# A change to a kernel

A Trainium2 kernel in Tile for eight cores. Each change is traced through the code before it is run; then its result is given, and at the end why.

## The inputs

From the reference program:

~~~python
kernel_name = 'mk_xattn_seq_d1_seqx_r4_59fe81'
~~~

The reference program's inputs, by name, type and shape, before any split over the cores:

~~~text
x: bfloat16 [2, 1024, 256]
ctx_1024: bfloat16 [2, 77, 256]
L0_xattn_Wq_s: bfloat16 [16, 256, 16]
L0_xattn_bq_s: bfloat16 [16, 16]
L0_xattn_Wk_s: bfloat16 [16, 256, 16]
L0_xattn_bk_s: bfloat16 [16, 16]
L0_xattn_Wv_s: bfloat16 [16, 256, 16]
L0_xattn_bv_s: bfloat16 [16, 16]
L0_xattn_W1: bfloat16 [256, 256]
L0_xattn_b1: bfloat16 [256]
L0_xattn_g1: bfloat16 [256]
L0_xattn_be1: bfloat16 [256]
L0_xattn_Wq_c: bfloat16 [16, 256, 16]
L0_xattn_bq_c: bfloat16 [16, 16]
L0_xattn_Wk_c: bfloat16 [16, 256, 16]
L0_xattn_bk_c: bfloat16 [16, 16]
L0_xattn_Wv_c: bfloat16 [16, 256, 16]
L0_xattn_bv_c: bfloat16 [16, 16]
L0_xattn_W2: bfloat16 [256, 256]
L0_xattn_b2: bfloat16 [256]
L0_xattn_g2: bfloat16 [256]
L0_xattn_be2: bfloat16 [256]
L0_xattn_g3: bfloat16 [256]
L0_xattn_be3: bfloat16 [256]
L0_xattn_Wf1: bfloat16 [256, 1024]
L0_xattn_bf1: bfloat16 [1024]
L0_xattn_Wf2: bfloat16 [1024, 256]
L0_xattn_bf2: bfloat16 [256]
~~~

## The kernel

This version passes the check below. Lines that stand in the diff are not repeated here, as marked.

~~~python
# ... lines 1 to 7 stand in the diff
ACT = mybir.ActivationFunctionType
EPS = 1e-5
NEG = -1.0e30
PRE = "L0_xattn_"
def input_shard_spec():
    return {
        "x": ("core_a", None, None),
        "ctx_1024": ("core_a", None, None),
    }
def kernel(tc, ins, outs):
    nc = tc.nc
    A = lambda t: t[tuple(slice(None) for _ in t.shape)]
    I = lambda n: A(ins[PRE + n])
    x, ctx, out = A(ins["x"]), A(ins["ctx_1024"]), A(outs[0])
    with (
        tc.sbuf_pool(name="const", bufs=1) as cp,
        tc.sbuf_pool(name="work", bufs=2) as wp,
        tc.psum_pool(name="psc", bufs=2) as psc,
        tc.psum_pool(name="pmm", bufs=4) as pmm,
        tc.manual_schedule(),
# ... lines 28 to 33 stand in the diff
            t = T([128, 16, 2, 16], BF, name)
# ... lines 35 to 42 stand in the diff
            if eng is nc.scalar:
                eng.copy(dst, src)
            else:
                eng.tensor_copy(out=dst, in_=src)
            return r
        def vload(eng, vec, i, nm):
            ap = I(nm)
            flat = ap.flatten() if len(ap.shape) > 1 else ap
            eng.dma_start(out=vec[i:i + 1, :], in_=flat.rearrange("(a n) -> a n", a=1))
        vec_a = T([3, 256], BF, "vec_a")
        nc.sync.dma_start(out=xs[:, 0:2, :], in_=xv[:, 0:2, :])
# ... lines 54 to 68 stand in the diff
        nc.vector.memset(eps_t[:], EPS)
        hmb = T([128, 8], BF, "hmb")
        nc.gpsimd.memset(hmb[:], 1.0)
        nc.gpsimd.affine_select(out=hmb[:], in_=hmb[:], pattern=[[-16, 8]], compare_op=ALU.is_ge,
                                fill=0.0, base=0, channel_multiplier=1)
        nc.gpsimd.affine_select(out=hmb[:], in_=hmb[:], pattern=[[16, 8]], compare_op=ALU.is_ge,
# ... lines 75 to 95 stand in the diff
            vc = T([128, 4, 16], F32, name)
            nc.vector.tensor_copy(out=vc[:, :, 0:k], in_=vp[:, :, 0:k])
            return vc
        def rstd_of(var, k):
            rs = wp.tile([128, 4], F32, name="rs", tag="rs")
            lv = wp.tile([128, 4], F32, name="lv", tag="lv")
            nc.scalar.activation(lv[:, 0:k], var, ACT.Ln, bias=eps_t[:])
            nc.scalar.activation(rs[:, 0:k], lv[:, 0:k], ACT.Exp, scale=-0.5)
            return rs
        xnT = T([128, 2, 1024], BF, "xnT")
        zall = T([128, 8, 256], BF, "zall")
        def stats2(i0):
            st = wp.tile([128, 2, 6], F32, name="st1", tag="st1")
            mv = wp.tile([128, 2, 2], F32, name="mv1", tag="mv1")
            for i in range(2):
# ... lines 111 to 171 stand in the diff
            sc = psc.tile([128, 2, 512], F32, name="sc", tag="sc")
            for b in range(2):
                nc.tensor.matmul(sc[:, b, 0:4 * w], lhsT=kT[:, hg, kb * 128:(kb + 1) * 128],
                                 rhs=QZ[c][hg][:, 4 * b:4 * b + 4, 128 - w:128], start=True, stop=True)
            if kd >= 0:
                for b in range(2):
                    nc.tensor.matmul(sc[:, b, 0:4 * w].rearrange("p (h w) -> p h w", h=4)[:, :, 0:32], lhsT=ident[:],
                                     rhs=mk[:].rearrange("p (a i) -> p a i", a=1).to_broadcast([128, 4, 32]),
# ... lines 180 to 431 stand in the diff
~~~

## The check

Each version is built for the chip and then run in the instruction-level simulator with its race detector on. The run must end, and the outputs must be finite and agree with the reference within bounds. A version can fail by a data race, a semaphore race, a deadlock, NaN or inf, wrong values, a read of memory that it has not written, or a refusal by the build. The simulator fills memory that was never written with NaN and refuses most reads of bytes that still belong to an earlier tile. Tile gives a tile its slot at its first write; tiles of one tag take their slots in the order in which the code first writes them, while other ready work may be reordered; a deadlock over slots is found when the kernel is built. The race detector takes semaphore waits and drains, with what follows from them, as order. Queue order serves between TensorE's matmuls and transposes, except in the row-tile case below; on another engine it does not order a compute instruction's write after an earlier compute instruction's read, whatever the distance. It also counts as data races, when nothing orders them, two engines on one PSUM bank and 32-partition quadrant, reads included; two matmuls from different row tiles of one tiling mode into one bank and quadrant; and two Pool instructions in which different Q7 cores both read or both write the same 16 partitions, the cores being counted from each operand's start partition. A wait on an engine's compute instruction covers its earlier compute instructions. Most reads of SBUF or PSUM bytes last written under another tensor's name are refused, padding included.

## Change 1, to the kernel above

~~~diff
--- before.py
+++ after.py
@@ -1,7 +1,8 @@
 import concourse.bass as bass
 import concourse.tile as tile
 from concourse import mybir
-from concourse.kernels.custom_comms.mesh import tile_mesh_allgather_device
+from concourse.libnrt import PhysicalAddress, get_dma_mask_from_physical, logical_to_physical_core_id
+from concourse.kernels.custom_comms.operand import DstId, remote_transfer
 BF = mybir.dt.bfloat16
 F32 = mybir.dt.float32
 ALU = mybir.AluOpType
@@ -28,6 +29,8 @@
     ):
         def T(shape, dt, name):
             return cp.tile(shape, dt, name=name)
+        def P(shape, dt, name):
+            return pmm.tile(shape, dt, name=name, tag="mm")
         xs = T([128, 8, 256], BF, "xs")
         xv = x[0].rearrange("(n p) c -> p n c", p=128)
         def wload_h(eng, name, nm):
@@ -35,8 +38,6 @@
             eng.dma_start(out=t[:].rearrange("p h n d -> p h (n d)"),
                           in_=I(nm).rearrange("h (p n) d -> p h (n d)", n=2))
             return t
-        def hcols(t, n, h0, h1):
-            return t[:, h0:h1, n, :]
         def wsplit(eng, t, name):
             r = T([128, 2, 256], BF, name)
             dst, src = r[:].rearrange("p n (h d) -> p n h d", h=16), t[:].rearrange("p h n d -> p n h d")
@@ -54,15 +55,28 @@
         nc.scalar.dma_start(out=xs[:, 2:4, :], in_=xv[:, 2:4, :])
         wk = wload_h(nc.sync, "wk", "Wk_s")
         wq = wload_h(nc.scalar, "wq", "Wq_s")
-        nc.scalar.add_instruction(mybir.InstLoadActFuncSet(name=nc.get_next_instruction_name(), act_func_set_id=6, engine=mybir.EngineType.Activation))
+        nc.scalar.add_instruction(mybir.InstLoadActFuncSet(
+            name=nc.get_next_instruction_name(), act_func_set_id=6, engine=mybir.EngineType.Activation))
         vload(nc.sync, vec_a, 0, "g1")
-        vload(nc.sync, vec_a, 1, "be1")
         nc.sync.dma_start(out=xs[:, 4:8, :], in_=xv[:, 4:8, :])
         wv = wload_h(nc.sync, "wv", "Wv_s")
         ct = T([128, 256], BF, "ct")
         nc.sync.dma_start(out=ct[0:77, :], in_=ctx[0])
         wkc = wload_h(nc.sync, "wkc", "Wk_c")
         wvc = wload_h(nc.sync, "wvc", "Wv_c")
+        vec_b = T([7, 256], BF, "vec_b")
+        for i, nm in enumerate(("bv_s", "bq_c", "bv_c", "g2", "be2", "g3", "be3")):
+            vload(nc.sync, vec_b, i, nm)
+        def wload_n(name, nm, k, e):
+            t = T([128, k, e], BF, name)
+            nc.sync.dma_start(out=t[:], in_=I(nm).rearrange("(n p) e -> p n e", p=128))
+            return t
+        w1 = wload_n("w1", "W1", 2, 256)
+        wqc = wload_h(nc.sync, "wqc", "Wq_c")
+        w2 = wload_n("w2", "W2", 2, 256)
+        wf1 = T([128, 2, 1024], BF, "wf1")
+        nc.sync.dma_start(out=wf1[:], in_=I("Wf1").rearrange("(p n) e -> p n e", n=2))
+        wf2 = wload_n("wf2", "Wf2", 8, 256)
         ones = T([128, 512], BF, "ones")
         nc.vector.memset(ones[:], 1.0)
         eps_t = T([128, 1], F32, "eps")
@@ -75,21 +89,48 @@
                                 fill=0.0, base=15, channel_multiplier=-1)
         hm = T([128, 8, 128], BF, "hm")
         nc.vector.tensor_copy(out=hm[:], in_=hmb[:].rearrange("p (h a) -> p h a", a=1).to_broadcast([128, 8, 128]))
+        vload(nc.gpsimd, vec_a, 1, "be1")
         vload(nc.gpsimd, vec_a, 2, "bq_s")
         ident = T([128, 128], BF, "ident")
         nc.gpsimd.memset(ident[:], 1.0)
         nc.gpsimd.affine_select(out=ident[:], in_=ident[:], pattern=[[1, 128]], compare_op=ALU.is_equal,
                                 fill=0.0, base=0, channel_multiplier=-1)
+        wks = wsplit(nc.gpsimd, wk, "wks")
         pid_g = nc.gpsimd.partition_id()
+        pid_t = nc.tensor.partition_id()
+        mw = T([128, 132], BF, "mw")
+        nc.gpsimd.memset(mw[:], 0.0)
+        nc.gpsimd.affine_select(out=mw[:], in_=mw[:], pattern=[[1, 132]], compare_op=ALU.is_ge,
+                                fill=NEG, base=0, channel_multiplier=-1)
+        mk = T([128, 32], BF, "mk")
+        nc.gpsimd.tensor_copy(out=mk[:], in_=mw[:].rearrange("p (i f) -> p f i", f=4)[:, bass.ds(pid_g % 4, 1), 0:32].rearrange("p f i -> p (f i)"))
+        vaug = T([128, 8, 16, 17], BF, "vaug")
+        nc.gpsimd.memset(vaug[:, :, :, 16:17], 1.0)
+        PT = {(c, hg): T([128, 4 + 4 * c, 8, 128], BF, f"pt{c}{hg}") for c in range(2) for hg in range(2)}
+        def clear_pt(c):
+            for hg in range(2):
+                for kd in range(1, 4):
+                    nc.gpsimd.memset(PT[c, hg][:, 4 * c + kd, :, 0:32 * kd], 0.0)
+        clear_pt(0)
         xo = T([128, 2, 256], BF, "xo")
         xov = x[0].rearrange("(ch p f) c -> f p ch c", f=4, p=128)
         nc.gpsimd.dma_start(out=xo[:], in_=xov[bass.ds(pid_g % 4, 1)].rearrange("f p ch c -> (f p) ch c"))
-        pid_t = nc.tensor.partition_id()
-        warm = pmm.tile([128, 512], F32, name="warm", tag="mm")
-        for _ in range(9):
-            nc.tensor.matmul(warm[:], lhsT=ones[:, 0:128], rhs=ones[:], start=True, stop=True)
+        BOFF = {"b1": 0, "b2": 256, "bf2": 512, "bf1": 768}
+        bpad = T([128, 1792], BF, "bpad")
+        nc.gpsimd.memset(bpad[:], 0.0)
+        for nm, o in BOFF.items():
+            n = 1024 if nm == "bf1" else 256
+            nc.gpsimd.dma_start(out=bpad[0:1, o:o + n], in_=I(nm).rearrange("(a n) -> a n", a=1))
+        vcaug = T([128, 16, 17], BF, "vcaug")
+        nc.gpsimd.memset(vcaug[:, :, 16:17], 1.0)
+        wkcs = wsplit(nc.gpsimd, wkc, "wkcs")
+        clear_pt(1)
+        wqcs = wsplit(nc.gpsimd, wqc, "wqcs")
+        def keep_warm(t, k, n=512):
+            for _ in range(k):
+                nc.tensor.matmul(t[:, 0:n], lhsT=ones[:, 0:128], rhs=ones[:, 0:n], start=True, stop=True)
         def columns(vec, k, name):
-            vp = pmm.tile([128, 4, 16], BF, name="vp", tag="mm")
+            vp = P([128, 4, 16], BF, "vp")
             for n in range(2):
                 nc.tensor.transpose(vp[:, n, 0:k], vec[0:k, :].rearrange("r (p n) -> r n p", n=2)[:, n, :], ident[0:k, 0:k])
                 nc.tensor.transpose(vp[:, 2 + n, 0:k], vec[0:k, n * 128:(n + 1) * 128], ident[0:k, 0:k])
@@ -111,61 +152,62 @@
                 nc.vector.bn_stats(st[:, i, :], xs[:, i0 + i, :])
             for i in range(2):
                 nc.vector.bn_aggr(mv[:, i, :], st[:, i, :])
-            return mv, rstd_of(mv[:, :, 1], 2)
-        def z2(i0, mv, rs, engs):
+            return mv
+        def z2(i0, mv, rs):
             for i in range(2):
-                engs[i].tensor_scalar(out=zall[:, i0 + i, :], in0=xs[:, i0 + i, :], scalar1=mv[:, i, 0:1], scalar2=rs[:, i:i + 1],
-                                      op0=ALU.subtract, op1=ALU.mult)
-        def ztrans(half, first):
-            tp = pmm.tile([128, 2, 512], BF, name="tp", tag="mm")
+                nc.vector.tensor_scalar(out=zall[:, i0 + i, :], in0=xs[:, i0 + i, :], scalar1=mv[:, i, 0:1], scalar2=rs[:, i:i + 1],
+                                        op0=ALU.subtract, op1=ALU.mult)
+        def evac(eng, dst, src, scale=None, bias=None):
+            if eng is nc.scalar:
+                kw = {}
+                if scale is not None:
+                    kw["scale"] = scale
+                if bias is not None:
+                    kw["bias"] = bias
+                nc.scalar.activation(dst, src, ACT.Identity if kw else ACT.Copy, **kw)
+            elif scale is not None:
+                nc.vector.tensor_scalar(out=dst, in0=src, scalar1=scale, scalar2=bias, op0=ALU.mult, op1=ALU.add)
+            elif bias is not None:
+                nc.vector.tensor_scalar(out=dst, in0=src, scalar1=bias, scalar2=None, op0=ALU.add)
+            else:
+                nc.vector.tensor_copy(out=dst, in_=src)
+        def ztrans(half, engs):
+            tps = [P([128, 512], BF, f"tp{n}") for n in range(2)]
             for i in range(4):
                 for n in range(2):
-                    nc.tensor.transpose(tp[:, n, i * 128:(i + 1) * 128],
+                    nc.tensor.transpose(tps[n][:, i * 128:(i + 1) * 128],
                                         zall[:, half * 4 + i, :].rearrange("p (c n) -> p n c", n=2)[:, n, :], ident[:])
             for n in range(2):
-                dst = xnT[:, n, half * 512:(half + 1) * 512]
-                if n == 0 and first:
-                    nc.scalar.activation(dst, tp[:, n, 0:512], ACT.Identity, bias=vca[:, n, 1:2], scale=vca[:, n, 0:1])
-                else:
-                    nc.vector.tensor_scalar(out=dst, in0=tp[:, n, 0:512], scalar1=vca[:, n, 0:1], scalar2=vca[:, n, 1:2],
-                                            op0=ALU.mult, op1=ALU.add)
+                evac(engs[n], xnT[:, n, half * 512:(half + 1) * 512], tps[n][:], vca[:, n, 0:1], vca[:, n, 1:2])
         kT = T([128, 2, 1024], BF, "kT")
         QZ = [[T([128, 8, 128], BF, f"qz{c}{hg}") for hg in range(2)] for c in range(2)]
+        QT = [[T([128, 128], BF, f"qt{c}{hg}") for hg in range(2)] for c in range(2)]
         def kproj(hg, half, eng):
-            ps = pmm.tile([128, 512], F32, name="kp", tag="mm")
+            ps = P([128, 512], F32, "kp")
             for n in range(2):
                 nc.tensor.matmul(ps[:], lhsT=wks[:, n, hg * 128:(hg + 1) * 128],
                                  rhs=xnT[:, n, half * 512:(half + 1) * 512], start=(n == 0), stop=(n == 1))
-            if eng == "a":
-                nc.scalar.copy(kT[:, hg, half * 512:(half + 1) * 512], ps[:])
-            else:
-                nc.vector.tensor_copy(out=kT[:, hg, half * 512:(half + 1) * 512], in_=ps[:])
-        def qproj(c):
-            ps = pmm.tile([128, 2, 128], F32, name="qp", tag="mm")
-            for hg in range(2):
-                for n in range(2):
-                    nc.tensor.matmul(ps[:, hg, :], lhsT=wqs[:, n, hg * 128:(hg + 1) * 128],
-                                     rhs=xnT[:, n, c * 512:(c + 1) * 512].rearrange("p (i f) -> p f i", f=4)[:, bass.ds(pid_t % 4, 1), :],
-                                     start=(n == 0), stop=(n == 1))
-            return ps
-        def qz(c, hg, ps):
-            qt = wp.tile([128, 128], BF, name="qt", tag="qt")
-            nc.vector.tensor_scalar(out=qt[:], in0=ps[:, hg, :], scalar1=vca[:, 2 + hg, 2:3], scalar2=None, op0=ALU.add)
-            nc.vector.tensor_tensor(out=QZ[c][hg][:], in0=hm[:], in1=qt[:].rearrange("p (a q) -> p a q", a=1).to_broadcast([128, 8, 128]),
-                                    op=ALU.mult)
-        vaug = T([128, 8, 16, 17], BF, "vaug")
-        def vproj(kb2, eng):
-            ps = pmm.tile([128, 512], F32, name="vps", tag="mm")
+            evac(eng, kT[:, hg, half * 512:(half + 1) * 512], ps[:])
+        def qproj(c, hg, eng):
+            ps = P([128, 128], F32, "qp")
+            for n in range(2):
+                nc.tensor.matmul(ps[:], lhsT=wqs[:, n, hg * 128:(hg + 1) * 128],
+                                 rhs=xnT[:, n, c * 512:(c + 1) * 512].rearrange("p (i f) -> p f i", f=4)[:, bass.ds(pid_t % 4, 1), :],
+                                 start=(n == 0), stop=(n == 1))
+            evac(eng, QT[c][hg][:], ps[:], bias=vca[:, 2 + hg, 2:3])
+        def qz(c, hg, parts=1):
+            w = 8 // parts
+            for i in range(0, 8, w):
+                nc.vector.tensor_tensor(out=QZ[c][hg][:, i:i + w, :], in0=hm[:, i:i + w, :],
+                                        in1=QT[c][hg][:].rearrange("p (a q) -> p a q", a=1).to_broadcast([128, w, 128]), op=ALU.mult)
+        def vproj(kb2):
+            ps = P([128, 512], F32, "vps")
             for s in range(2):
                 kb = kb2 * 2 + s
                 for n in range(2):
                     nc.tensor.matmul(ps[:, s * 256:(s + 1) * 256], lhsT=xnT[:, n, kb * 128:(kb + 1) * 128],
-                                     rhs=hcols(wv, n, 0, 16), start=(n == 0), stop=(n == 1))
-            src = ps[:].rearrange("p (s h d) -> p s h d", s=2, h=16)
-            nc.vector.tensor_copy(out=vaug[:, kb2 * 2:kb2 * 2 + 2, :, 0:16], in_=src)
-        avs = {}
-        started = set()
-        PT = {(c, hg): T([128, 4 + 4 * c, 8, 128], BF, f"pt{c}{hg}") for c in range(2) for hg in range(2)}
+                                     rhs=wv[:, :, n, :], start=(n == 0), stop=(n == 1))
+            evac(nc.vector, vaug[:, kb2 * 2:kb2 * 2 + 2, :, 0:16], ps[:].rearrange("p (s h d) -> p s h d", s=2, h=16))
         def stage(c, hg, kb):
             kd = kb - 4 * c
             w = 128 - 32 * kd if kd > 0 else 128
@@ -180,252 +222,275 @@
                                      start=False, stop=True, skip_group_check=True)
             nc.scalar.activation(PT[c, hg][:, kb, :, 128 - w:128].rearrange("p (b h) w -> p b h w", b=2),
                                  sc[:, :, 0:4 * w].rearrange("p b (h w) -> p b h w", h=4), ACT.Exp, scale=4.0)
+        avs = {}
         def pv(c, hg, kb):
-            av = avs[c]
+            if kb == 0:
+                avs[c, hg] = P([128, 8, 17], F32, f"av{c}{hg}")
+            av = avs[c, hg]
             for i in range(8):
-                h = hg * 8 + i
-                nc.tensor.matmul(av[:, h, :], lhsT=PT[c, hg][:, kb, i, :], rhs=vaug[:, kb, h, :],
-                                 start=(c not in started), stop=True, skip_group_check=True)
-                started.add(c)
+                nc.tensor.matmul(av[:, i, :], lhsT=PT[c, hg][:, kb, i, :], rhs=vaug[:, kb, hg * 8 + i, :],
+                                 start=(kb == 0 and i == 0), stop=True, skip_group_check=True)
         KZ = T([128, 16, 77], BF, "KZ")
         y = T([128, 2, 256], BF, "y")
-        BOFF = {"b1": 0, "b2": 256, "bf2": 512, "bf1": 768}
-        bpad = T([1, 1792], BF, "bpad")
+        res = {}
         def bias_to_res(c, nm):
-            nc.tensor.matmul(res[:, c, :], lhsT=ones[0:1, 0:128], rhs=bpad[:, BOFF[nm]:BOFF[nm] + 256], start=False, stop=True,
+            nc.tensor.matmul(res[c][:], lhsT=ones[:, 0:128], rhs=bpad[:, BOFF[nm]:BOFF[nm] + 256], start=False, stop=True,
                              skip_group_check=True)
-        def heads_out(c, av, bcol, w, bias, tail):
-            rec = wp.tile([128, 16], F32, name="rec", tag="rec")
+        def open_res(c):
+            res[c] = P([128, 256], F32, f"res{c}")
+            nc.tensor.matmul(res[c][:], lhsT=ident[:], rhs=xo[:, c, :], start=True, stop=True, skip_group_check=True)
+            bias_to_res(c, "b1")
+        def half_out(hg, av, bcol, saT, eng):
+            rec = wp.tile([128, 8], F32, name="rec", tag="rec")
             nc.vector.reciprocal(rec[:], av[:, :, 16])
-            sa = wp.tile([128, 16, 16], BF, name="sa", tag="sa")
+            sa = wp.tile([128, 8, 16], BF, name="sa", tag="sa")
             nc.vector.tensor_tensor(out=sa[:], in0=av[:, :, 0:16],
-                                    in1=rec[:].rearrange("p (h a) -> p h a", a=1).to_broadcast([128, 16, 16]), op=ALU.mult)
-            yield
-            tp = pmm.tile([128, 2, 128], BF, name="tps", tag="mm")
-            saf = sa[:].rearrange("p h d -> p (h d)")
-            for n in range(2):
-                nc.tensor.transpose(tp[:, n, :], saf[:, n * 128:(n + 1) * 128], ident[:])
-            bias_to_res(c, bias)
-            saT = wp.tile([128, 2, 128], BF, name="saT", tag="saT")
-            for n in range(2):
-                bc = vcb[:, 2 + n, bcol:bcol + 1]
-                if tail and n == 0:
-                    nc.scalar.activation(saT[:, n, :], tp[:, n, :], ACT.Identity, bias=bc)
-                else:
-                    nc.vector.tensor_scalar(out=saT[:, n, :], in0=tp[:, n, :], scalar1=bc, scalar2=None, op0=ALU.add)
-            yield
-            for n in range(2):
-                nc.tensor.matmul(res[:, c, :], lhsT=saT[:, n, :], rhs=w[:, n, :], start=False, stop=True, skip_group_check=True)
+                                    in1=rec[:].rearrange("p (h a) -> p h a", a=1).to_broadcast([128, 8, 16]), op=ALU.mult)
+            yield
+            tp = P([128, 128], BF, "tps")
+            nc.tensor.transpose(tp[:], sa[:].rearrange("p h d -> p (h d)"), ident[:])
+            evac(eng, saT[:, hg, :], tp[:], bias=vcb[:, 2 + hg, bcol:bcol + 1])
+            yield
+        def add_proj(c, saT, w, hg):
+            nc.tensor.matmul(res[c][:], lhsT=saT[:, hg, :], rhs=w[:, hg, :], start=False, stop=True, skip_group_check=True)
         def norm_T(c, g, be, dst, tail):
             st = wp.tile([128, 6], F32, name="st", tag="st")
-            nc.vector.bn_stats(st[:], res[:, c, :])
+            nc.vector.bn_stats(st[:], res[c][:])
             mv = wp.tile([128, 2], F32, name="mv", tag="mv")
             nc.vector.bn_aggr(mv[:], st[:])
             rs = rstd_of(mv[:, 1:2], 1)
             z = wp.tile([128, 256], BF, name="z", tag="z")
-            nc.vector.tensor_scalar(out=z[:], in0=res[:, c, :], scalar1=mv[:, 0:1], scalar2=rs[:, 0:1],
+            nc.vector.tensor_scalar(out=z[:], in0=res[c][:], scalar1=mv[:, 0:1], scalar2=rs[:, 0:1],
                                     op0=ALU.subtract, op1=ALU.mult)
             yield
-            tp = pmm.tile([128, 2, 128], BF, name="tpn", tag="mm")
-            for n in range(2):
-                nc.tensor.transpose(tp[:, n, :], z[:].rearrange("p (c n) -> p n c", n=2)[:, n, :], ident[:])
-            for n in range(2):
-                if tail and n == 0:
-                    nc.scalar.activation(dst[:, n, :], tp[:, n, :], ACT.Identity, bias=vcb[:, n, be:be + 1], scale=vcb[:, n, g:g + 1])
-                else:
-                    nc.vector.tensor_scalar(out=dst[:, n, :], in0=tp[:, n, :], scalar1=vcb[:, n, g:g + 1], scalar2=vcb[:, n, be:be + 1],
-                                            op0=ALU.mult, op1=ALU.add)
-            yield
-        def chain(c, tail):
+            if tail:
+                tps = [psc.tile([128, 128], BF, name="tpn", tag="sc")[:] for n in range(2)]
+            else:
+                t = P([128, 2, 128], BF, "tpn")
+                tps = [t[:, 0, :], t[:, 1, :]]
+            for n in range(2):
+                nc.tensor.transpose(tps[n], z[:].rearrange("p (c n) -> p n c", n=2)[:, n, :], ident[:])
+            for n in range(2):
+                evac(nc.scalar if tail and n == 0 else nc.vector, dst[:, n, :], tps[n], vcb[:, n, g:g + 1], vcb[:, n, be:be + 1])
+            yield
+        def q_cross(zT, tail):
+            if tail:
+                qps = [psc.tile([128, 128], F32, name="qcp", tag="sc")[:] for n in range(2)]
+            else:
+                t = P([128, 2, 128], F32, "qcp")
+                qps = [t[:, 0, :], t[:, 1, :]]
+            qc = wp.tile([128, 2, 128], BF, name="qc", tag="qc")
+            for hg in range(2):
+                for n in range(2):
+                    nc.tensor.matmul(qps[hg], lhsT=wqcs[:, n, hg * 128:(hg + 1) * 128], rhs=zT[:, n, :], start=(n == 0), stop=(n == 1))
+                evac(nc.scalar if tail and hg == 1 else nc.vector, qc[:, hg, :], qps[hg], bias=vcb[:, 2 + hg, 1:2])
+            return qc
+        def cross(hg, b, qc, ptc, sc):
+            for i in (range(8) if b is None else range(4 * b, 4 * b + 4)):
+                nc.tensor.matmul(sc[0:77, i // 4, (i % 4) * 128:(i % 4 + 1) * 128], lhsT=KZ[:, hg * 8 + i, :],
+                                 rhs=qc[:, hg, :], start=True, stop=True)
+            if b is None:
+                nc.scalar.activation(ptc[0:77, hg, :, :].rearrange("p (b h) w -> p b (h w)", b=2), sc[0:77], ACT.Exp, scale=4.0)
+            else:
+                nc.scalar.activation(ptc[0:77, hg, 4 * b:4 * b + 4, :].rearrange("p h w -> p (h w)"), sc[0:77, b, :], ACT.Exp, scale=4.0)
+        def pvc(hg, av, ptc):
+            for i in range(8):
+                nc.tensor.matmul(av[:, i, :], lhsT=ptc[0:77, hg, i, :], rhs=vcaug[0:77, hg * 8 + i, :], start=(i == 0),
+                                 stop=True, skip_group_check=True)
+        def ffn_up(zT, b, tail):
+            hp = P([128, 512], F32, "hp")
+            hT = wp.tile([128, 512], BF, name="hT", tag="hT")
+            for f in range(4 * b, 4 * b + 4):
+                o = hp[:, (f % 4) * 128:(f % 4 + 1) * 128]
+                nc.tensor.matmul(o, lhsT=bpad[:, 768 + f * 128:768 + (f + 1) * 128], rhs=ones[:, 0:128], start=True, stop=False)
+                for n in range(2):
+                    nc.tensor.matmul(o, lhsT=wf1[:, n, f * 128:(f + 1) * 128], rhs=zT[:, n, :], start=False, stop=(n == 1))
+            if tail and b == 0:
+                nc.scalar.activation(hT[:], hp[:], ACT.Relu)
+            else:
+                nc.vector.tensor_scalar(out=hT[:], in0=hp[:], scalar1=0.0, scalar2=None, op0=ALU.max)
+            return hT
+        def ffn_down(c, hT, b):
+            for f in range(4 * b, 4 * b + 4):
+                nc.tensor.matmul(res[c][:], lhsT=hT[:, (f % 4) * 128:(f % 4 + 1) * 128], rhs=wf2[:, f, :],
+                                 start=False, stop=True, skip_group_check=True)
+        def chain0():
+            c = 0
+            saT = wp.tile([128, 2, 128], BF, name="saT", tag="saT")
             open_res(c)
-            yield from heads_out(c, avs[c], 0, w1, "b1", tail)
-            yield
+            yield from half_out(0, avs[c, 0], 0, saT, nc.vector)
+            add_proj(c, saT, w1, 0)
+            yield from half_out(1, avs[c, 1], 0, saT, nc.vector)
+            add_proj(c, saT, w1, 1)
             zT = wp.tile([128, 2, 128], BF, name="zT", tag="zT")
-            yield from norm_T(c, 3, 4, zT, tail)
-            qp = pmm.tile([128, 2, 128], F32, name="qcp", tag="mm")
-            for hg in range(2):
-                for n in range(2):
-                    nc.tensor.matmul(qp[:, hg, :], lhsT=wqcs[:, n, hg * 128:(hg + 1) * 128], rhs=zT[:, n, :],
-                                     start=(n == 0), stop=(n == 1))
-            qc = wp.tile([128, 2, 128], BF, name="qc", tag="qc")
-            for hg in range(2):
-                bc = vcb[:, 2 + hg, 1:2]
-                if tail and hg == 1:
-                    nc.scalar.activation(qc[:, hg, :], qp[:, hg, :], ACT.Identity, bias=bc)
-                else:
-                    nc.vector.tensor_scalar(out=qc[:, hg, :], in0=qp[:, hg, :], scalar1=bc, scalar2=None, op0=ALU.add)
-            yield
-            av = pmm.tile([128, 16, 17], F32, name="avc", tag="mm")
-            ptc = wp.tile([128, 16, 128], BF, name="ptc", tag="ptc")
-            def sc_exp(hg):
+            yield from norm_T(c, 3, 4, zT, False)
+            qc = q_cross(zT, False)
+            yield
+            ptc = wp.tile([128, 2, 8, 128], BF, name="ptc", tag="ptc")
+            for hg in range(2):
                 sc = psc.tile([128, 2, 512], F32, name="scc", tag="sc")
-                for i in range(8):
-                    nc.tensor.matmul(sc[0:77, i // 4, (i % 4) * 128:(i % 4 + 1) * 128], lhsT=KZ[:, hg * 8 + i, :],
-                                     rhs=qc[:, hg, :], start=True, stop=True)
-                for b in range(2):
-                    if tail:
-                        nc.scalar.activation(ptc[0:77, hg * 8 + b * 4:hg * 8 + b * 4 + 4, :].rearrange("p h w -> p (h w)"), sc[0:77, b, :],
-                                             ACT.Exp, scale=4.0)
-                if not tail:
-                    nc.scalar.activation(ptc[0:77, hg * 8:hg * 8 + 8, :].rearrange("p (b h) w -> p b (h w)", b=2), sc[0:77], ACT.Exp, scale=4.0)
-            def pvc(hg):
-                for i in range(8):
-                    h = hg * 8 + i
-                    nc.tensor.matmul(av[:, h, :], lhsT=ptc[0:77, h, :], rhs=vcaug[0:77, h, :], start=(h == 0),
-                                     stop=True, skip_group_check=True)
-            sc_exp(0)
-            yield
-            sc_exp(1)
-            pvc(0)
-            yield
-            pvc(1)
-            yield
-            yield from heads_out(c, av, 2, w2, "b2", tail)
-            yield
+                cross(hg, None, qc, ptc, sc)
+                yield
+            bias_to_res(c, "b2")
+            saT = wp.tile([128, 2, 128], BF, name="saT", tag="saT")
+            for hg in range(2):
+                av = P([128, 8, 17], F32, "avc")
+                pvc(hg, av, ptc)
+                yield from half_out(hg, av, 2, saT, nc.vector)
+                add_proj(c, saT, w2, hg)
             zT = wp.tile([128, 2, 128], BF, name="zT", tag="zT")
-            yield from norm_T(c, 5, 6, zT, tail)
-            hp = psc.tile([128, 2, 512], F32, name="hp", tag="sc")
-            hT = wp.tile([128, 2, 512], BF, name="hT", tag="hT")
+            yield from norm_T(c, 5, 6, zT, False)
             bias_to_res(c, "bf2")
-            for b in range(2):
-                for f in range(4 * b, 4 * b + 4):
-                    o = hp[:, f // 4, (f % 4) * 128:(f % 4 + 1) * 128]
-                    nc.tensor.matmul(o, lhsT=bpad[:, 768 + f * 128:768 + (f + 1) * 128], rhs=ones[0:1, 0:128], start=True, stop=False)
-                    for n in range(2):
-                        nc.tensor.matmul(o, lhsT=wf1[:, n, f * 128:(f + 1) * 128], rhs=zT[:, n, :], start=False, stop=(n == 1))
-                if tail and b == 0:
-                    nc.scalar.activation(hT[:, b, :], hp[:, b, :], ACT.Relu)
-                else:
-                    nc.vector.tensor_scalar(out=hT[:, b, :], in0=hp[:, b, :], scalar1=0.0, scalar2=None, op0=ALU.max)
-            yield
-            for f in range(8):
-                nc.tensor.matmul(res[:, c, :], lhsT=hT[:, f // 4, (f % 4) * 128:(f % 4 + 1) * 128], rhs=wf2[:, f, :],
-                                 start=False, stop=True, skip_group_check=True)
-            nc.vector.tensor_copy(out=y[:, c, :], in_=res[:, c, :])
-        mv0, rs0 = stats2(0)
-        mv1, rs1 = stats2(2)
-        z2(0, mv0, rs0, (nc.vector, nc.vector))
-        wks = wsplit(nc.scalar, wk, "wks")
+            h0 = ffn_up(zT, 0, False)
+            yield
+            h1 = ffn_up(zT, 1, False)
+            ffn_down(c, h0, 0)
+            yield
+            ffn_down(c, h1, 1)
+            nc.vector.tensor_copy(out=y[:, c, :], in_=res[c][:])
+            yield
+        def run(g):
+            for _ in g:
+                pass
+        warm = P([128, 512], F32, "warm")
+        keep_warm(warm, 9)
+        mv0 = stats2(0)
+        rs0 = rstd_of(mv0[:, :, 1], 2)
+        mv1 = stats2(2)
+        rs1 = rstd_of(mv1[:, :, 1], 2)
+        z2(0, mv0, rs0)
         wqs = wsplit(nc.scalar, wq, "wqs")
-        z2(2, mv1, rs1, (nc.vector, nc.vector))
+        z2(2, mv1, rs1)
         vca = columns(vec_a, 3, "vca")
-        ztrans(0, True)
-        mv2, rs2 = stats2(4)
-        qp0 = qproj(0)
-        kproj(0, 0, "a")
-        qz(0, 0, qp0)
-        kproj(1, 0, "a")
-        qz(0, 1, qp0)
-        mw = T([128, 132], BF, "mw")
-        nc.gpsimd.memset(mw[:], 0.0)
-        nc.gpsimd.affine_select(out=mw[:], in_=mw[:], pattern=[[1, 132]], compare_op=ALU.is_ge,
-                                fill=NEG, base=0, channel_multiplier=-1)
-        mk = T([128, 32], BF, "mk")
-        nc.gpsimd.tensor_copy(out=mk[:], in_=mw[:].rearrange("p (i f) -> p f i", f=4)[:, bass.ds(pid_g % 4, 1), 0:32].rearrange("p f i -> p (f i)"))
-        nc.gpsimd.memset(vaug[:, :, :, 16:17], 1.0)
-        for hg in range(2):
-            for kd in range(1, 4):
-                nc.gpsimd.memset(PT[0, hg][:, kd, :, 0:32 * kd], 0.0)
-        vec_b = T([7, 256], BF, "vec_b")
-        for i, nm in enumerate(("bv_s", "bq_c", "bv_c", "g2", "be2", "g3", "be3")):
-            vload(nc.sync, vec_b, i, nm)
-        def wload_n(name, nm, k, e):
-            t = T([128, k, e], BF, name)
-            nc.sync.dma_start(out=t[:], in_=I(nm).rearrange("(n p) e -> p n e", p=128))
-            return t
-        w1 = wload_n("w1", "W1", 2, 256)
-        for nm, o in BOFF.items():
-            n = 1024 if nm == "bf1" else 256
-            nc.gpsimd.dma_start(out=bpad[0:1, o:o + n], in_=I(nm).rearrange("(a n) -> a n", a=1))
-        wqc = wload_h(nc.sync, "wqc", "Wq_c")
-        w2 = wload_n("w2", "W2", 2, 256)
-        wf1 = T([128, 2, 1024], BF, "wf1")
-        nc.sync.dma_start(out=wf1[:], in_=I("Wf1").rearrange("(p n) e -> p n e", n=2))
-        wf2 = wload_n("wf2", "Wf2", 8, 256)
-        wkcs = wsplit(nc.gpsimd, wkc, "wkcs")
-        wqcs = wsplit(nc.gpsimd, wqc, "wqcs")
-        for c in range(2):
-            avs[c] = pmm.tile([128, 16, 17], F32, name=f"av{c}", tag="mm")
+        mv2 = stats2(4)
+        ztrans(0, (nc.scalar, nc.vector))
+        rs2 = rstd_of(mv2[:, :, 1], 2)
+        qproj(0, 0, nc.vector)
+        kproj(0, 0, nc.scalar)
+        qz(0, 0, 2)
+        qproj(0, 1, nc.vector)
+        qz(0, 1)
+        kproj(1, 0, nc.scalar)
+        mv3 = stats2(6)
         stage(0, 0, 0)
-        mv3, rs3 = stats2(6)
-        vproj(0, "v")
+        rs3 = rstd_of(mv3[:, :, 1], 2)
+        z2(4, mv2, rs2)
+        vproj(0)
         stage(0, 0, 1)
-        vproj(1, "v")
-        z2(4, mv2, rs2, (nc.gpsimd, nc.gpsimd))
-        z2(6, mv3, rs3, (nc.gpsimd, nc.gpsimd))
+        z2(6, mv3, rs3)
+        vproj(1)
         stage(0, 0, 2)
         pv(0, 0, 0)
+        ztrans(1, (nc.vector, nc.vector))
         stage(0, 0, 3)
         pv(0, 0, 1)
         stage(0, 1, 0)
-        ztrans(1, False)
         pv(0, 0, 2)
         stage(0, 1, 1)
-        qp1 = qproj(1)
-        qz(1, 0, qp1)
         pv(0, 0, 3)
-        qz(1, 1, qp1)
+        qproj(1, 0, nc.vector)
+        qz(1, 0, 2)
         stage(0, 1, 2)
         pv(0, 1, 0)
         stage(0, 1, 3)
         pv(0, 1, 1)
+        qproj(1, 1, nc.vector)
+        kproj(0, 1, nc.vector)
         vcb = columns(vec_b, 7, "vcb")
-        vcaug = T([128, 16, 17], BF, "vcaug")
-        nc.gpsimd.memset(vcaug[:, :, 16:17], 1.0)
-        for hg in range(2):
-            for kd in range(1, 4):
-                nc.gpsimd.memset(PT[1, hg][:, 4 + kd, :, 0:32 * kd], 0.0)
         cT = T([128, 2, 77], BF, "cT")
         kc = T([128, 2, 77], BF, "kc")
         def ctx_a():
-            tpc = pmm.tile([128, 2, 128], BF, name="tpc", tag="mm")
+            tpc = P([128, 2, 128], BF, "tpc")
             for n in range(2):
                 nc.tensor.transpose(tpc[:, n, 0:77], ct[0:77, :].rearrange("p (c n) -> p n c", n=2)[:, n, :], ident[0:77, 0:77])
-            nc.vector.tensor_copy(out=cT[:], in_=tpc[:, :, 0:77])
+            evac(nc.vector, cT[:], tpc[:, :, 0:77])
         def ctx_b():
-            kcp = pmm.tile([128, 2, 128], F32, name="kcp", tag="mm")
+            kcp = P([128, 2, 128], F32, "kcp")
             for hg in range(2):
                 for n in range(2):
                     nc.tensor.matmul(kcp[:, hg, 0:77], lhsT=wkcs[:, n, hg * 128:(hg + 1) * 128], rhs=cT[:, n, :], start=(n == 0), stop=(n == 1))
-            nc.vector.tensor_copy(out=kc[:], in_=kcp[:, :, 0:77])
-            for hg in range(2):
-                nc.vector.tensor_tensor(out=KZ[:, hg * 8:hg * 8 + 8, :], in0=hm[:, :, 0:77],
+            evac(nc.vector, kc[:], kcp[:, :, 0:77])
+            for hg in range(2):
+                nc.gpsimd.tensor_tensor(out=KZ[:, hg * 8:hg * 8 + 8, :], in0=hm[:, :, 0:77],
                                         in1=kc[:, hg:hg + 1, :].to_broadcast([128, 8, 77]), op=ALU.mult)
         def ctx_c():
-            vcp = pmm.tile([128, 256], F32, name="vcp", tag="mm")
-            for n in range(2):
-                nc.tensor.matmul(vcp[0:77, :], lhsT=cT[:, n, :], rhs=hcols(wvc, n, 0, 16), start=(n == 0), stop=(n == 1))
-            nc.vector.tensor_copy(out=vcaug[0:77, :, 0:16], in_=vcp[0:77, :].rearrange("p (h d) -> p h d", h=16))
-        order = [(1, hg, kb) for kh in range(2) for hg in range(2) for kb in range(4 * kh, 4 * kh + 4)]
-        res = None
-        def open_res(c):
-            nonlocal res
-            res = pmm.tile([128, 2, 256], F32, name=f"res{c}", tag="mm")
-            nc.tensor.matmul(res[:, c, :], lhsT=ident[:], rhs=xo[:, c, :], start=True, stop=True, skip_group_check=True)
-        ch = chain(0, False)
-        extra = {0: lambda: pv(0, 1, 2), 1: lambda: pv(0, 1, 3), 2: lambda: kproj(0, 1, "v"), 3: lambda: kproj(1, 1, "v"),
-                 4: lambda: vproj(2, "v"), 5: lambda: vproj(3, "v"), 6: ctx_a}
-        for k, s in enumerate(order):
-            stage(*s)
-            if k in extra:
-                extra[k]()
-            if k == 7:
-                ctx_b()
-                ctx_c()
-            if k >= 2:
-                pv(*order[k - 2])
-            if k >= 2:
-                next(ch, None)
-        pv(*order[-2])
-        pv(*order[-1])
-        for _ in ch:
-            pass
-        for _ in chain(1, True):
-            pass
-        every = T([128, 8, 512], BF, "every")
-        tile_mesh_allgather_device(tc, every[:], y[:].rearrange("p c e -> p (c e)"), "R p f -> S p R f", replica_groups=[list(range(8))])
-        for b in range(2):
-            for ch in range(2):
-                ov = out[b].rearrange("(ch p j) c -> ch p j c", ch=2, j=4)[ch]
-                (nc.sync if ch == 0 else nc.scalar).dma_start(
-                    out=ov, in_=every[:, 4 * b:4 * b + 4, ch * 256:(ch + 1) * 256])
+            vcp = P([128, 256], F32, "vcp")
+            for n in range(2):
+                nc.tensor.matmul(vcp[0:77, :], lhsT=cT[:, n, :], rhs=wvc[:, :, n, :], start=(n == 0), stop=(n == 1))
+            evac(nc.vector, vcaug[0:77, :, 0:16], vcp[0:77, :].rearrange("p (h d) -> p h d", h=16))
+        every = T([128, 2, 8, 256], BF, "every")
+        def send(cc, c):
+            slot = cc.sems[c]
+            for arm in tc.SwitchCoreId([mybir.EngineType.Pool], n=256):
+                rank = arm.logical % 8
+                phys = [logical_to_physical_core_id(arm.logical - rank + r, arm.node_id_4, trn_type="TRN2") for r in range(8)]
+                if rank == 0:
+                    cc.wait_entry_barrier(synchronizes=[every[:, c]])
+                    inc = sum(bin(get_dma_mask_from_physical(phys[r], phys[0])).count("1") for r in range(1, 8))
+                    cc.wait_inc(slot, inc, acquire=[every[:, c]])
+                else:
+                    pa = PhysicalAddress.from_phys(phys[0])
+                    cc.remote_dma_fused([remote_transfer(
+                        dst_ids=[DstId(rid=pa.rid, pnc=pa.pnc)], dma_engine_mask=get_dma_mask_from_physical(phys[rank], phys[0]),
+                        remote_sem=slot.sem, src=y[:, c, :], dst=every[:, c, rank, :])])
+        ov = out.rearrange("b (ch p j) e -> b ch p j e", ch=2, j=4)
+        def store(c):
+            nc.sync.dma_start(out=ov[0, c, :, 0, :], in_=y[:, c, :])
+            nc.sync.dma_start(out=ov[0, c, :, 1:4, :], in_=every[:, c, 1:4, :])
+            nc.scalar.dma_start(out=ov[1, c], in_=every[:, c, 4:8, :])
+        with tc.collective(replica_groups=[list(range(8))], shared_outs=[every[:]], sems=2) as cc:
+            order = [(1, hg, kb) for hg in range(2) for kb in range(8)]
+            ch = chain0()
+            extra = {
+                0: lambda: pv(0, 1, 2),
+                1: lambda: (pv(0, 1, 3), ctx_a()),
+                2: lambda: vproj(2),
+                3: lambda: (qz(1, 1), ctx_b()),
+                4: lambda: vproj(3),
+                5: ctx_c,
+                6: lambda: kproj(1, 1, nc.vector),
+            }
+            saT1 = T([128, 2, 128], BF, "saT1")
+            for k, s in enumerate(order):
+                stage(*s)
+                if k >= 2:
+                    pv(*order[k - 2])
+                if k in extra:
+                    extra[k]()
+                if k >= 2:
+                    next(ch, None)
+                if k == 11:
+                    run(half_out(0, avs[1, 0], 0, saT1, nc.vector))
+            pv(*order[-2])
+            pv(*order[-1])
+            run(ch)
+            send(cc, 0)
+            open_res(1)
+            add_proj(1, saT1, w1, 0)
+            run(half_out(1, avs[1, 1], 0, saT1, nc.vector))
+            add_proj(1, saT1, w1, 1)
+            zT = wp.tile([128, 2, 128], BF, name="zT", tag="zT")
+            run(norm_T(1, 3, 4, zT, True))
+            qc = q_cross(zT, True)
+            ptc = wp.tile([128, 2, 8, 128], BF, name="ptc", tag="ptc")
+            sct = [psc.tile([128, 2, 512], F32, name="scc", tag="sc") for hg in range(2)]
+            for hg in range(2):
+                for b in range(2):
+                    cross(hg, b, qc, ptc, sct[hg])
+            bias_to_res(1, "b2")
+            saT = wp.tile([128, 2, 128], BF, name="saT", tag="saT")
+            avc = [P([128, 8, 17], F32, "avc") for hg in range(2)]
+            for hg in range(2):
+                pvc(hg, avc[hg], ptc)
+                run(half_out(hg, avc[hg], 2, saT, nc.vector))
+                add_proj(1, saT, w2, hg)
+            zT = wp.tile([128, 2, 128], BF, name="zT", tag="zT")
+            run(norm_T(1, 5, 6, zT, True))
+            bias_to_res(1, "bf2")
+            hs = [ffn_up(zT, b, True) for b in range(2)]
+            for b in range(2):
+                ffn_down(1, hs[b], b)
+            nc.vector.tensor_copy(out=y[:, 1, :], in_=res[1][:])
+            send(cc, 1)
+            store(0)
+            store(1)
~~~

### Trace

1. Diff, in order.
 - Imports: `tile_mesh_allgather_device` goes; physical-id helpers, `DstId` and `remote_transfer` come.
 - `P` wraps `pmm.tile(..., tag="mm")`. `hcols` becomes `wv[:, :, n, :]`.
 - Weight and bias loads move up on the sync queue; `vec_a` row 1 moves to the Pool queue.
 - On Pool: `wks` split, `mw`/`mk`, ones column of `vaug`, `clear_pt(0)` and `clear_pt(1)`, `bpad` now [128,1792] and zeroed, `wkcs`, `wqcs`.
 - `z2` is all VectorE; `evac` is new; `ztrans` uses two tiles; `QT` is persistent; `qproj` is per hg.
 - `avs` is split per (c, hg) as [128,8,17]; `res` is per c as [128,256].
 - The chain becomes `chain0` plus a straight tail; tail tiles `tpn` and `qcp` take tag "sc".
 - `every` becomes [128,2,8,256]; `send` writes only to rank 0; `store` writes `out` on every core.

2. Pool queue and new constants. `wsplit(nc.gpsimd, wk, ...)` waits for the `wk` load and is an SBUF to SBUF copy. `bpad` is zeroed, then row 0 is loaded at 0, 256, 512 and 768 up to 1792. `lhsT=ones[:, 0:128], rhs=bpad[...]` contracts 128 rows, and rows 1 to 127 add zero. The FFN form `lhsT=bpad[:, 768 + f * 128:...]` with `rhs=ones[:, 0:128]` gives the bias per output partition; f=7 ends at 1792. The memset and loads overlap in bytes of one tile, which Tile orders. GpSimd touches no PSUM: `KZ` multiplies `hm` and `kc`, both in SBUF and both starting at partition 0, so each core keeps its own partitions.

3. Are all bytes of `PT` written before `pv` reads them? For c=1, kb=6: kd=2, w=64; `stage` writes columns 64:128 and `clear_pt(1)` clears `4*1+2`, columns 0:64. For c=0, kb=3: w=32, clear 0:96. For kd<=0, w=128. `vaug[..., 16]` comes from Pool and 0:16 from `vproj`. Covered.

4. Work slots, bufs=2. `mv0`, `mv1` are read by `z2(0, ...)` and `z2(2, ...)` before `mv2 = stats2(4)` writes a third. `rs2` and `rs3` follow the same reads. `mv3` reuses `mv1`. `qz` reads persistent `QT`, so `qz(1, 1)` delayed to k=3 holds no slot. Its use is `stage(1,1,0)` at k=8.

5. Do four "mm" slots suffice?
 - Before the loop: `pv(0,0,0)` opens av00. `ztrans(1)` adds two, making 3. `pv(0,1,0)` opens av01; `qproj(1,1)`, `kproj(0,1)` and `columns` each take one further and release it.
 - k=2: av10 opens, 3 live; `vproj(2)` is the fourth and leaves by `evac`. `open_res(0)` takes that place, 4 live. `half_out(0, ...)` reads av00 for the last time, leaving av01, av10, res0.
 - k=3: kcp is fourth and leaves, then tps is fourth and leaves.
 - k=4: `vproj(3)` is fourth; then `half_out(1)` reads av01 out, leaving av10, res0.
 - k=5 to 8: vcp, tps, kp, tpn, qcp one at a time, at most 3.
 - k=10: av11 opens, 3. k=11: avc is fourth, read by rec and sa at once; then av10 is read out after its last matmul at k=9, and tps finds a place.
 - k=13: avc with av11 and res0, 3. The tail of `chain0` has one hp at a time beside those.
 - Tail: res1 with av11, then with one avc at a time, each read out before its tps; later res1 with two hp.
 No writer waits for a release that stands later on its own queue.

6. "sc" slots: each holds two banks, so two slots plus four "mm" banks fill eight. In the tail, two tpn are evacuated before two qcp, and those before two scc. ScalarE reads of scc wait only on matmuls already issued.

7. Accumulation bits. `start=(kb == 0 and i == 0)` clears the bank for av{c}{hg}; i=1..7 of kb=0 find clear bits and overwrite, and later kb add. With one tile per hg there is no second group in the bank. `res[c]` starts with `ident` times `xo`; all later matmuls add. In `hp`, each f's `start=True` clears bits after the earlier f has finished, and nothing further adds there. This agrees with the Trainium skill's PSUM page, by which a first matmul clears bits, not data.

8. Shared banks between engines. In `ztrans(0)` ScalarE and VectorE read separate tiles; likewise tail tpn and qcp. Non-tail forms share one bank but use VectorE alone. In tail `cross`, TensorE writes bank b=1 while ScalarE reads b=0. These are different banks.

9. Data order in the loop. `vproj(2)` at k=2 gives kb 4,5, used by `pv(1,0,4)` at k=6; `vproj(3)` at k=4 precedes `pv(1,0,6)` at k=8. `kproj(1,1)` at k=6 precedes `stage(1,1,4)` at k=12. `KZ` is queued at k=3, used at k=9; `vcaug` at k=5, used at k=11. `vcb` is made before the loop. `saT1[:,0]` is written at k=11 and `saT1[:,1]` in the tail, each before its `add_proj`.

10. Exchange. In `send(cc, c)` rank 0 waits, on its own semaphore per c, for the summed mask bits of ranks 1 to 7, under `acquire=[every[:, c]]`. Ranks 1 to 7 send `y[:, c, :]` to `every[:, c, rank, :]`. Separate slots mean c=1 arrivals cannot fill the c=0 count. The later write of `y[:, 1, :]` does not touch the `y[:, 0, :]` still being sent. The Trainium skill does not say what `wait_entry_barrier` does, nor how a sender learns that rank 0 is ready.

11. `store` on rank 0: `out[0, c, :, 0, :]` comes from its own `y`, 1:4 and 4:8 from `every`. Slot 0 of `every`, which nobody writes, is not read. The mapping of rank to (batch, j) equals the old `4 * b:4 * b + 4`, and `ch` is c. Right on rank 0.

12. What do ranks 1 to 7 store? They run the same `store`, yet no line writes their `every`. Their `out` receives never-written bytes. Whether that fails depends on whether those cores' outputs count and whether a plain DMA of unwritten bytes is refused; the code prints no output spec. No compute instruction consumes the bytes. The care for slot 0 shows a design in which core 0's `out` is the result.

13. Weighing. Slots, banks, bits and data order all close. The riskiest new access is the read of `every[:, c, 1:4, :]`: on rank 0 it is closed by `cc.wait_inc(slot, inc, acquire=[every[:, c]])`; on other ranks it stays open, as an unwritten read or NaN if every core is judged. Second is the unseen entry barrier. The forecast is a pass, with real doubt from step 12.

Verdict before the run: it passes the check (chance of passing: 60 in 100).

### Result

The version read memory that it had not written, or went out of bounds.

~~~text
concourse.bass_interp.WorkerFailure: Worker process crashed during simulation: 7 (exit code 1)
Worker 7 raised RuntimeError: Attempt to read data for sbuf tensor every_461 (id: 72) accessed memory that's uninitialized
~~~

## Trying a fix

Step 12 found this fault: worker 7 is one of ranks 1 to 7, and its `store` reads tensor `every_461`, which no transfer fills there. The repair is to run `store` only in the arm of rank 0, the one core that gathers.

~~~diff
--- before.py
+++ after.py
@@ -429,4 +429,5 @@
                     inc = sum(bin(get_dma_mask_from_physical(phys[r], phys[0])).count("1") for r in range(1, 8))
                     cc.wait_inc(slot, inc, acquire=[every[:, c]])
+                    store(c)
                 else:
                     pa = PhysicalAddress.from_phys(phys[0])
@@ -436,7 +437,7 @@
         ov = out.rearrange("b (ch p j) e -> b ch p j e", ch=2, j=4)
         def store(c):
-            nc.sync.dma_start(out=ov[0, c, :, 0, :], in_=y[:, c, :])
-            nc.sync.dma_start(out=ov[0, c, :, 1:4, :], in_=every[:, c, 1:4, :])
-            nc.scalar.dma_start(out=ov[1, c], in_=every[:, c, 4:8, :])
+            nc.gpsimd.dma_start(out=ov[0, c, :, 0, :], in_=y[:, c, :])
+            nc.gpsimd.dma_start(out=ov[0, c, :, 1:4, :], in_=every[:, c, 1:4, :])
+            nc.gpsimd.dma_start(out=ov[1, c], in_=every[:, c, 4:8, :])
         with tc.collective(replica_groups=[list(range(8))], shared_outs=[every[:]], sems=2) as cc:
             order = [(1, hg, kb) for hg in range(2) for kb in range(8)]
@@ -493,4 +494,2 @@
             nc.vector.tensor_copy(out=y[:, 1, :], in_=res[1][:])
             send(cc, 1)
-            store(0)
-            store(1)
~~~

Inside the rank 0 arm the stores wait for that arm's count, and they use the Pool queue because the switch covers only Pool. Ranks 1 to 7 no longer read `every`. They leave `out` unwritten, which fails if their outputs are judged; the design of sending only to rank 0 speaks against that. The other risk is a DMA inside a switch arm within the collective. A pass is somewhat more likely than a failure. Chance of passing: 62 in 100.

The patched version passed the check.

The pass confirms that the stores were the refused reads. The patch cures the fault: only rank 0 now runs `store`, and there its two reads of `every` wait for the count of that arm; the patched version was not run on a chip. The store that reads `y[:, c, :]` touches no acquired buffer, so it does not wait for the count, though the text of the try says so of all the stores. It gives up the sync and scalar queues for the stores, and the Pool queue holds them all. Ranks 1 to 7 leave `out` unwritten; that this passed suggests that the check does not judge their `out`. Initialising `every` on each core would be another place, but those ranks would then store filler.

## Why change 1 failed

The rule is the check's: memory must be written before most reads of it, on every core, and a plain DMA's read counts. Before the change `tile_mesh_allgather_device` filled `every` on each core, so the stores could stand outside any rank arm.

On a chip the unpatched stores would likely complete and leave stale bytes in the `out` of ranks 1 to 7, with rank 0 unaffected; not run.

The trace in hindsight. Step 12 found the very read, then let the case go with "No compute instruction consumes the bytes" and a guess that core 0's `out` is the result. Neither answers the check, which refuses a read of memory that the version has not written, without sparing DMAs or cores whose output is not compared. `store(0)` and `store(1)` stood outside the rank arms, so the printed code settled it. Step 13 ranked this certain read beside a guess about judging and still forecast a pass. The guess that only core 0's `out` counts fits the passing run, but it could not save a read that is refused before any output is compared.

Step 10's "rank 0 waits" is loose: as called here, `wait_inc` only declares a coming count and holds no engine. Among what waits for it are the later reads and writes of `every[:, c]`: in the failing version the stores from `every` after the arms join, where the join pads the other arms' count up to that of the rank 0 arm, and in the patched version the stores from `every` inside the rank 0 arm. The doubt in step 10 about how a sender learns that rank 0 is ready named no fault, and the patched version keeps those lines.

To carry over. When an all-gather is replaced by sends to one rank, trace each other rank through the code after the arms: a store that all ranks run must read bytes that have been written on each of them, by its own code or by a peer's transfer, DMA reads included.
